# A change to a kernel

A Trainium2 kernel in raw Bass. Each change is traced through the code before it is run; then its result is given, and at the end why.

## The inputs

From the reference program:

~~~python
kernel_name = 'mk_gnn_ffn_d1_gnn_r64_0a989c'
~~~

The reference program's inputs, by name, type and shape:

~~~text
x: float32 [10000, 512]
src: int32 [5000]
dst: int32 [5000]
edge_attr_64: float32 [5000, 64]
L0_gnn_W1: float32 [1088, 512]
L0_gnn_b1: float32 [512]
L0_gnn_W2: float32 [512, 512]
L0_gnn_b2: float32 [512]
L0_gnn_W3: float32 [1024, 512]
L0_gnn_b3: float32 [512]
L0_gnn_W4: float32 [512, 512]
L0_gnn_b4: float32 [512]
L0_gnn_gamma: float32 [512]
L0_gnn_beta: float32 [512]
L0_ffn_W1: float32 [32, 512]
L0_ffn_b1: float32 [32]
L0_ffn_W2: float32 [32, 32]
L0_ffn_b2: float32 [32]
L0_ffn_W3: float32 [512, 32]
L0_ffn_b3: float32 [512]
~~~

## The kernel

This version passes the check below. Parts that the changes do not touch are left out, as marked.

~~~python
import concourse.bass as bass
from concourse import mybir
from contextlib import ExitStack
def gnn_ffn_kernel(
    nc: bass.Bass,
    x: bass.AP,
    src_cols: bass.AP,
    dst: bass.AP,
    dst_cols: bass.AP,
    edge_attr: bass.AP,
    W1: bass.AP,
    b1: bass.AP,
# ... lines 13 to 33 left out
):
# ... lines 35 to 40 left out
    N, D = x.shape
    E = dst.shape[0]
    DE = edge_attr.shape[1]
    H = F_b1.shape[0]
    P = 125
    S = 4
    R = P * S
    KD = D // 128
    KF = 2 * KD + 1
    NE = E // R
# ... lines 51 to 53 left out
    EXP_MAX = 4.0e8
    SPLIT = 112
    HIGH = 2.0 ** 32
    DT = 1.0 / (N - 1)
    G = 4
# ... lines 59 to 66 left out
    with ctx:
# ... lines 68 to 73 left out
        banks = [psum(f"bank{i}") for i in range(8)]
# ... lines 75 to 99 left out
        row_cols = sb("row_cols", [128, 7, KD])
        rule = sb("rule", [KV, NQ])
        fb3 = sb("fb3", [128, KD])
        fb1 = sb("fb1", [128, 1])
        fb2 = sb("fb2", [128, 1])
        fW2 = sb("fW2", [128, 128])
        blocks = sb("blocks", [128, 128])
        groups_before = sb("groups_before", [128, 128])
        M_T = sb("M_T", [H, H])
        M_half = sb("M_half", [128, 128])
        M_full = sb("M_full", [128, 128])
        M_six = sb("M_six", [128, 128])
        M_one = sb("M_one", [128, 128])
        slope = sb("slope", [128, 1])
        bias_half = sb("bias_half", [128, 1])
        bias_full = sb("bias_full", [128, 1])
# ... lines 116 to 118 left out
        y0b3 = sb("y0b3", [128, KD, 2])
# ... lines 120 to 174 left out
        earlier = sb("earlier", [P, P])
# ... lines 176 to 215 left out
        node_staging = sb_in(staged_nodes)("node_staging", [128, 2, KD, D])
# ... lines 217 to 229 left out
        fW1T = sb("fW1T", [128, KD, 128])
        fW3 = sb("fW3", [128, KD, 128])
# ... lines 232 to 257 left out
        for name in (
# ... lines 259 to 262 left out
            "n_staged1 n_staged n_hi n_lo x_in x_in1 x_in2 x_in3 agg_in agg_in1 xs_done xv_done ln_var ln_rstd xf_done "
# ... lines 264 to 266 left out
            "o_set  o_mat_up o_mats o_slope_up o_slope y0_stat y0_guess y0_newton y0_made y0T_up y0T "
# ... lines 268 to 270 left out
            "o_consts_in o_mats_in o_b3_in o_rule_in row_steps row_sides row_newton row0_sum pre_ln pre_newton "
# ... lines 272 to 308 left out
        O_EARLY = 2 + 3 * G + 1
        O_MATS = 2 * G + 3
        O_RULE = 3 * G
        O_SET = 5 + G + G * (G - 1) // 2
# ... lines 313 to 315 left out
        LAST = (4, 5, 0, 1)
# ... lines 317 to 365 left out
        def _(sp):
# ... lines 367 to 378 left out
            for to, of in (
# ... lines 380 to 384 left out
            ):
                sp.dma_start(to, of, allow_slow_non_contiguous=True).then_inc(s["smalls_in"], 16)
# ... lines 387 to 395 left out
            sp.wait_ge(s["o_set"], 5)
            for to, of in (
                [(fb3[:, :], F_b3.rearrange("(k p) -> p k", p=128)), (rule[:, :], node_rule), (row_x[:, :], x[0:1, :])]
                + [(fb1[H * g:H * (g + 1), :], F_b1.rearrange("(h a) -> h a", a=1)) for g in range(G)]
                + [(fb2[H * g:H * (g + 1), :], F_b2.rearrange("(h a) -> h a", a=1)) for g in range(G)]
                + [(fW2[H * g:H * (g + 1), H * g:H * (g + 1)], F_W2T) for g in range(G)]
            ):
                sp.dma_start(to, of, allow_slow_non_contiguous=True).then_inc(s["o_consts_in"], 16)
# ... lines 404 to 435 left out
            for n in range(2):
                sp.dma_start(node_staging[:, n, :, :], node_pieces[n][0]).then_inc(s[("n_staged", "n_staged1")[n]], 16)
            sp.wait_ge(s["layer_up"], 2 * KD * (NE - 1) + KD)
            for g in range(G):
                sp.dma_start(fW1T[:, :, H * g:H * (g + 1)], F_W1T.rearrange("(k p) h -> p k h", p=128),
                             allow_slow_non_contiguous=True).then_inc(s["o_mats_in"], 16)
                sp.dma_start(fW3[:, :, H * g:H * (g + 1)], F_W3.rearrange("(k p) h -> p k h", p=128),
                             allow_slow_non_contiguous=True).then_inc(s["o_mats_in"], 16)
            for part in range(3):
                sp.dma_start(steps_in[H * part:H * (part + 1), :], F_W3T).then_inc(s["o_mats_in"], 16)
# ... lines 446 to 465 left out
            sp.wait_ge(s["row_steps"], 8)
# ... lines 467 to 470 left out
            for g in range(G):
                cols = slice(g * T, (g + 1) * T)
                for to, of, rows_of in ((0, 0, NQ), (NQ, H, KV - H), (NQ + KV - H, NQ, H - NQ - (KV - H))):
                    sp.dma_start(ruleT[H * g + to:H * g + to + rows_of, :], time_rule[of:of + rows_of, cols]).then_inc(s["o_rule_in"], 16)
            sp.wait_ge(s["row_steps"], 18)
# ... lines 476 to 480 left out
            for to, of in enumerate((3, 4, 1, 1, 2)):
                sp.dma_start(steps_in[3 * H + to:3 * H + to + 1, :], b3_parts(of)).then_inc(s["y0_row"], 16)
# ... lines 483 to 527 left out
        def _(pool):
# ... lines 529 to 540 left out
            nc.gpsimd.memset(blocks[:, :], 0.0).then_inc(s["o_set"], 1)
            nc.gpsimd.memset(groups_before[:, :], 0.0).then_inc(s["o_set"], 1)
            nc.gpsimd.memset(fW2[:, :], 0.0).then_inc(s["o_set"], 1)
            nc.gpsimd.memset(V[:, :], 0.0).then_inc(s["o_set"], 1)
            nc.gpsimd.memset(hq[:, :], 0.0).then_inc(s["o_set"], 1)
            pool.wait_ge(s["o_set"], 5)
# ... lines 547 to 572 left out
            def scatter(i, q, first=False, last=False):
# ... lines 574 to 576 left out
                nc.gpsimd.indirect_dma_start(
                    message_sums[:, :], bass.IndirectOffsetOnAxis(ap=(sum_row_last if last else sum_row_i)[:, q:q + 1], axis=0),
                    zsum[0:P, q, :], None, compute_op=ALU.add,
# ... lines 580 to 601 left out
            o_set = 5
            for g in range(G):
                pool.wait_ge(s["o_set"], o_set)
                nc.gpsimd.memset(blocks[H * g:H * (g + 1), H * g:H * (g + 1)], 1.0).then_inc(s["o_set"], 1)
                o_set += 1
                for later in range(g + 1, G):
                    pool.wait_ge(s["o_set"], o_set)
# ... lines 609 to 611 left out
                    ).then_inc(s["o_set"], 1)
                    o_set += 1
            pool.wait_ge(s["o_set"], O_SET)
# ... lines 615 to 622 left out
            def nodes(j, b):
                for q in range(S):
                    n = S * j + q
                    at_x, at_y = has_x(j, q, 6), has(j, q, -5)
                    if at_x or at_y:
# ... lines 628 to 634 left out
                        nc.gpsimd.tensor_scalar(var_eps[:, q, at], mv[:, q, at, 1], EPS, 1.0, ALU.add, ALU.mult).then_inc(s["ln_var"], 1)
# ... lines 636 to 644 left out
                    if has(j, q, -6):
# ... lines 646 to 652 left out
                        nc.gpsimd.tensor_tensor(ob[:, c, w, :], ob[:, c, w, :], yb[:, w, :], ALU.add).then_inc(s["yx_done"], 1)
                    if has(j, q, 2):
# ... lines 655 to 659 left out
                        nc.gpsimd.tensor_tensor(xnb[:, c, w, :], xraw[:, c, w, :], b4_bc[:, :], ALU.add).then_inc(s["xnb_done"], 1)
            run_nodes(pool, nodes)
        @block.scalar
        def _(act):
            def split_high(n, to, of):
                nc.scalar.activation(to, of, ACT.Copy).then_inc(s["split_hi"], 1)
# ... lines 666 to 677 left out
            def rows_rstd(i):
# ... lines 679 to 681 left out
                nc.scalar.activation(e_rstd[:, :], e_lnv[:, :], ACT.Exp, scale=-0.5).then_inc(s["ln_guess"], 1)
# ... lines 683 to 685 left out
            def rows_norm(i, part):
                act.wait_ge(s["newton"], 6 * (i + 1))
                for a in (2 * part, 2 * part + 1):
                    nc.scalar.activation(rows[:, a, :], rows[:, a, :], ACT.Identity, bias=e_shift[:, a:a + 1],
                                         scale=e_rstd[:, a:a + 1]).then_inc(s["rows_normed"], 1)
# ... lines 691 to 710 left out
            def factor(n, m):
                r = tmp[:, m % 2, 0:R]
                act.wait_ge(s["exp_done"], n + 1)
                nc.scalar.activation(r, r, ACT.Square, bias=high_col[:, :], scale=HIGH).then_inc(s["sq_done"], 1)
                act.wait_ge(s["sq_done"], n + 1)
                nc.scalar.activation(r, r, ACT.Ln, bias=half_col[:, :], scale=0.5 / HIGH ** 2).then_inc(s["log_done"], 1)
                act.wait_ge(s["log_done"], n + 1)
                nc.scalar.activation(r, r, ACT.Exp, scale=-1.0).then_inc(s["r_done"], 1)
            def high(n, m, to):
                act.wait_ge(s["m_done"], n + 1)
                nc.scalar.activation(to[:, m, :], tmp[:, 4 + m % 2, 0:R], ACT.Copy).then_inc(s["hi_done"], 1)
# ... lines 722 to 790 left out
            def row_guess(n, at):
                act.wait_ge(s["row_steps"], n)
                nc.scalar.activation(row_s[:, at, 0:1], row_mv[:, at, 1:2], ACT.Ln, bias=eps_col[0:1, :]).then_inc(s["row_steps"], 1)
                act.wait_ge(s["row_steps"], n + 1)
                nc.scalar.activation(row_s[:, at, 1:2], row_s[:, at, 0:1], ACT.Exp, scale=-0.5).then_inc(s["row_steps"], 1)
            def update_weights(n):
                act.wait_ge(s[("n_staged", "n_staged1")[n]], 16)
                nc.scalar.activation(node_pieces[n][1], node_staging[:, n, :, :], ACT.Copy).then_inc(s["n_hi"], 1)
# ... lines 799 to 811 left out
            z_high(NE - 1, 0, at=LAST[0])
            z_high(NE - 1, 1, at=LAST[1])
            for q in range(2, S):
                z_high(NE - 1, q, at=LAST[q])
                sums_out(NE - 1, q - 2, at=LAST[q - 2])
            for q in range(S - 2, S):
                sums_out(NE - 1, q, at=LAST[q])
            act.wait_ge(s["row_steps"], 11)
            nc.scalar.activation(row_cols[:, 3, :], row_cols[:, 2, :], ACT.Exp).then_inc(s["row_steps"], 1)
            act.wait_ge(s["row_steps"], 14)
            nc.scalar.activation(row_cols[:, 5, :], row_cols[:, 4, :], ACT.Ln, bias=two_col[:, :]).then_inc(s["row_steps"], 1)
            act.wait_ge(s["row_steps"], 15)
            nc.scalar.activation(row_cols[:, 5, :], row_cols[:, 5, :], ACT.Exp, scale=-1.0).then_inc(s["row_steps"], 1)
            act.wait_ge(s["o_mats_in"], 16 * O_MATS)
# ... lines 826 to 831 left out
            nc.scalar.activation(rstd[:, :, 0], shift[:, :, 0], ACT.Exp, scale=-0.5).then_inc(s["pre_ln"], 1)
            row_guess(21, 1)
            act.wait_ge(s["pre_newton"], 6)
            for q in range(S):
                nc.scalar.activation(xraw[:, 0, q, :], xraw[:, 0, q, :], ACT.Identity, bias=shift[:, q, 0:1],
                                     scale=rstd[:, q, 0:1]).then_inc(s["xn_done"], 1)
# ... lines 838 to 840 left out
            nc.scalar.activation(y0_s[:, 1:2], y0_s[:, 0:1], ACT.Exp, scale=-0.5).then_inc(s["y0_guess"], 1)
            act.wait_ge(s["o_consts_in"], 16 * O_EARLY)
# ... lines 843 to 848 left out
            def picard(it):
                act.wait_ge(s["q_a"], it + 1)
                nc.scalar.activation(gq[:, :], banks[0][0:H, 0:NQ], ACT.Tanh, bias=fb1[0:H, :]).then_inc(s["q_g"], 1)
# ... lines 852 to 860 left out
            act.wait_ge(s["o_slope"], 3)
            for n in range(len(STAGES) + STAGE_LAG):
                if n < len(STAGES):
                    st, c = STAGES[n]
                    bias = (fb1, bias_half, bias_half, bias_full)[st]
# ... lines 866 to 899 left out
            def nodes(j, b):
                for q in range(S):
# ... lines 902 to 910 left out
                    if has(j, q, 0):
                        act.wait_ge(s["ne_done"], n + 1)
                        nc.scalar.activation(mish[:, k, :], mish[:, k, :], ACT.Square, bias=high_col[:, :],
                                             scale=HIGH).then_inc(s["nq_done"], 1)
                        act.wait_ge(s["nq_done"], n + 1)
                        nc.scalar.activation(mish[:, k, :], mish[:, k, :], ACT.Ln, bias=half_col[:, :],
                                             scale=0.5 / HIGH ** 2).then_inc(s["nl_done"], 1)
                        act.wait_ge(s["nl_done"], n + 1)
                        nc.scalar.activation(mish[:, k, :], mish[:, k, :], ACT.Exp, scale=-1.0).then_inc(s["nr_done"], 1)
                    if has_x(j, q, 5):
# ... lines 921 to 923 left out
                        nc.scalar.activation(xraw[:, c, w, :], xraw[:, c, w, :], ACT.Identity, bias=shift[:, f, 0:1],
                                             scale=rstd[:, f, 0:1]).then_inc(s["xn_done"], 1)
# ... lines 926 to 930 left out
                    if has(j, q, -6):
                        m, w, f = n - 6, (q - 6) % S, (q + 3) % S
                        act.wait_ge(s["yf_done"], m + 1)
                        nc.scalar.activation(yb[:, w, :], yb[:, w, :], ACT.Identity, bias=shift[:, f, 1:2],
                                             scale=rstd[:, f, 1:2]).then_inc(s["yn_done"], 1)
# ... lines 936 to 943 left out
        def _(dve):
# ... lines 945 to 958 left out
            def refine(small, var, chain, count):
                v, r, sq = small
                nc.vector.tensor_scalar(v, var, EPS, None, ALU.add).then_inc(s[chain], 1)
# ... lines 962 to 965 left out
                nc.vector.tensor_scalar(sq, sq, -0.5, 1.5, ALU.mult, ALU.add).then_inc(s[chain], 1)
# ... lines 967 to 1004 left out
            def message2(i, m):
# ... lines 1006 to 1009 left out
                nc.vector.scalar_tensor_tensor(w, banks[m][:, 0:R], b2_col[:, m:m + 1], r, ALU.add,
# ... lines 1011 to 1013 left out
                nc.vector.scalar_tensor_tensor(v, banks[m][:, 0:R], b2_col[:, m:m + 1], w, ALU.add,
                                               ALU.subtract).then_inc(s["m_done"], 1)
            def low(n, m, high, to):
                dve.wait_ge(s["hi_done"], n + 1)
                nc.vector.tensor_tensor(to[:, m, :], tmp[:, 4 + m % 2, 0:R], high[:, m, :].bitcast(f32),
# ... lines 1019 to 1041 left out
            def window(i, z=True, t=True, first=False):
                n = 2 * KD * i + KD - 1
                for q in range(S):
                    if z:
                        z_low(i - 1, q)
# ... lines 1047 to 1049 left out
                    if z and q:
                        row0_add(i - 1, q - 1, first and q == 1)
# ... lines 1052 to 1055 left out
            def layer2(i, z=True, t=True, ahead=True):
# ... lines 1057 to 1061 left out
                for m in range(KD):
# ... lines 1063 to 1065 left out
                    if z and m == 0:
                        row0_add(i - 1, S - 1)
# ... lines 1068 to 1085 left out
            def sum_rows(i):
# ... lines 1087 to 1090 left out
                nc.vector.tensor_reduce(n_earlier[:, :], same_earlier, AX.X, ALU.add).then_inc(s["seg"], 1)
                nc.vector.tensor_scalar(to_spare[:, :], dcol_f[:, :], -1.0, spare_row[:, :], ALU.mult, ALU.add).then_inc(s["seg"], 1)
# ... lines 1093 to 1097 left out
            def sum_rows_out(i):
                if not (isinstance(i, int) and i == 0):
                    dve.wait_ge(s["scattered"], 16 * S * i)
                nc.vector.tensor_tensor(sum_row_i[:, :], sum_row[:, :], dcol_f[:, :], ALU.add).then_inc(s["sumrow_made"], 1)
            def row0_add(i, q, first=False):
                if first:
                    dve.wait_ge(s["table_filled"], 16 * FILLS)
                dve.wait_ge(s["c_out"], S * i + q + 1)
                if not first:
                    wait_apart(dve, s["row0_sum"], S * i + q)
                nc.vector.tensor_tensor(b3_bc[96:P + 1, :], b3_bc[96:P + 1, :], zsum[96:P + 1, q, :], ALU.add).then_inc(s["row0_sum"], 1)
            def z_low(i, q, at=None):
                dve.wait_ge(s["z_hi"], S * i + q + 1)
                bank = banks[4 + q % 2 if at is None else at]
                nc.vector.tensor_tensor(zl[:, q % 2, :], bank[0:P, :], zh[:, q % 2, :].bitcast(f32),
                                        ALU.subtract).then_inc(s["z_lo"], 1)
            for part in range(S):
                rows_stats(0, part)
            rows_aggregate(0)
            rows_factors(0)
            rows_norm(0, 0)
            rows_norm(0, 1)
            for g in range(NT):
                group(0, g, first=True)
                if g == 1:
                    edge_weights(0)
            edge_weights(1)
            dve.wait_ge(s["bias_rows"], 2)
            attr_weights()
            edge_weights(3)
            edge_weights(4)
            layer1(0, seg=False, first=True)
            window(0, z=False)
            layer2(0, z=False)
            layer1(1)
            window(1, first=True)
            layer2(1)
            with dve.Fori(2, NE - 2) as i:
                layer1(i)
                window(i)
                layer2(i)
            layer1(NE - 2)
            window(NE - 2)
            layer2(NE - 2, ahead=False)
            def row_wait(n):
                dve.wait_ge(s["row_steps"], n)
            def update_weights(n):
                _, hi, lo = node_pieces[n]
                dve.wait_ge(s["n_hi"], n + 1)
                nc.vector.tensor_tensor(lo, node_staging[:, n, :, :], hi.bitcast(f32), ALU.subtract).then_inc(s["n_lo"], 1)
            layer1(NE - 1, ahead=False)
            z_low(NE - 2, 0)
            sum_rows_out(NE - 2)
            low(2 * KD * (NE - 1) + KD - 1, KD - 1, h1h, h1l)
            dve.wait_ge(s["o_consts_in"], 16 * O_EARLY)
            nc.vector.bn_stats(row_st[:, 0, :], row_x[:, :]).then_inc(s["row_steps"], 1)
            row_wait(1)
            nc.vector.bn_aggr(row_mv[:, 0, :], row_st[:, 0, :]).then_inc(s["row_steps"], 1)
            z_low(NE - 2, 1)
            row0_add(NE - 2, 0)
            update_weights(0)
            z_low(NE - 2, 2)
            row0_add(NE - 2, 1)
            row_wait(4)
            refine((row_s[:, 0, 2:3], row_s[:, 0, 1:2], row_s[:, 0, 3:4]), row_mv[:, 0, 1:2], "row_newton", 0)
            nc.vector.tensor_scalar(row_norm[:, :], row_x[:, :], row_mv[:, 0, 0:1], row_s[:, 0, 1:2],
                                    ALU.subtract, ALU.mult).then_inc(s["row_steps"], 1)
            z_low(NE - 2, 3)
            row0_add(NE - 2, 2)
            update_weights(1)
            row_wait(5)
            nc.vector.tensor_tensor(row_norm_b4[:, :], row_norm[:, :], b4_bc[0:1, :], ALU.add).then_inc(s["row_sides"], 1)
            n0 = 2 * KD * (NE - 1) + KD
            message2(NE - 1, 0)
            row0_add(NE - 2, S - 1)
            row_wait(6)
            nc.vector.tensor_copy(row_cols[:, 0, :], banks[6][:, 0:KD]).then_inc(s["row_steps"], 1)
            nc.vector.tensor_tensor(row_x_beta[:, :], row_x[:, :], beta_bc[0:1, :], ALU.add).then_inc(s["row_sides"], 1)
            message2(NE - 1, 1)
            low(n0, 0, msgh, msgl)
            shared(NE - 1)
            message2(NE - 1, 2)
            low(n0 + 1, 1, msgh, msgl)
            message2(NE - 1, 3)
            low(n0 + 2, 2, msgh, msgl)
# ... lines 1183 to 1190 stand in the diff
            for to, scale in ((M_half, DT / 2), (M_full, DT), (M_six, DT / 6), (M_one, 1.0)):
                nc.vector.scalar_tensor_tensor(to[:, :], banks[7][:, 0:128], scale, blocks[:, :], ALU.mult,
                                               ALU.mult).then_inc(s["o_mats"], 1)
            dve.wait_ge(s["o_slope_up"], 1)
            nc.vector.tensor_copy(slope[:, :], banks[7][:, 128:129]).then_inc(s["o_slope"], 1)
            dve.wait_ge(s["o_slope"], 1)
# ... lines 1197 to 1221 stand in the diff
                    nc.vector.bn_stats(stats[:, q, 0, :], xraw[:, 0, q, :]).then_inc(s["xs_done"], 1)
            dve.wait_ge(s["xs_done"], S)
            for q in range(S):
                nc.vector.bn_aggr(mv[:, q, 0, :], stats[:, q, 0, :]).then_inc(s["xv_done"], 1)
            nc.vector.memset(zeros[:, :], 0.0).then_inc(s["sums_set"], 1)
            nc.vector.memset(Pex[:, 0:1], 0.0).then_inc(s["sums_set"], 1)
            nc.vector.memset(y0b3_wide[:, :, :], 0.0).then_inc(s["y0_wide"], 1)
            wide = y0b3_wide[:, :, :].rearrange("p k (g c) -> p k g c", c=H)
            dve.wait_ge(s["y0_wide"], 1)
            nc.vector.tensor_copy(wide[:, :, :, NQ + 1], fb3[:, :].unsqueeze(2).to_broadcast([128, KD, G])).then_inc(s["y0_wide"], 1)
            dve.wait_ge(s["pre_ln"], 2)
            refine((var_eps[:, :, 0], rstd[:, :, 0], shift[:, :, 0]), mv[:, :, 0, 1], "pre_newton", 0)
            nc.vector.scalar_tensor_tensor(shift[:, :, 0], mv[:, :, 0, 0], -1.0, rstd[:, :, 0], ALU.mult,
                                           ALU.mult).then_inc(s["pre_newton"], 1)
            row_wait(18)
            nc.vector.tensor_tensor(row_y[:, :], banks[3][0:1, :], row_norm_b4[:, :], ALU.add).then_inc(s["row_steps"], 1)
            row_wait(19)
            nc.vector.bn_stats(row_st[:, 1, :], row_y[:, :]).then_inc(s["row_steps"], 1)
            row_wait(20)
            nc.vector.bn_aggr(row_mv[:, 1, :], row_st[:, 1, :]).then_inc(s["row_steps"], 1)
            row_wait(23)
            refine((row_s[:, 1, 2:3], row_s[:, 1, 1:2], row_s[:, 1, 3:4]), row_mv[:, 1, 1:2], "row_newton", 5)
            nc.vector.tensor_scalar(row_y[:, :], row_y[:, :], row_mv[:, 1, 0:1], row_s[:, 1, 1:2],
                                    ALU.subtract, ALU.mult).then_inc(s["row_steps"], 1)
            row_wait(24)
            nc.vector.tensor_tensor(row_y[:, :], row_y[:, :], gamma_bc[0:1, :], ALU.mult).then_inc(s["row_steps"], 1)
            row_wait(25)
            nc.vector.tensor_tensor(y0_x1[:, :], row_y[:, :], row_x_beta[:, :], ALU.add).then_inc(s["y0_stat"], 1)
            dve.wait_ge(s["y0_stat"], 1)
            nc.vector.bn_stats(y0_st[:, :], y0_x1[:, :]).then_inc(s["y0_stat"], 1)
            dve.wait_ge(s["y0_stat"], 2)
            nc.vector.bn_aggr(y0_mv[:, :], y0_st[:, :]).then_inc(s["y0_stat"], 1)
            dve.wait_ge(s["y0_stat"], 3)
            dve.wait_ge(s["y0_guess"], 2)
            refine((y0_s[:, 2:3], y0_s[:, 1:2], y0_s[:, 3:4]), y0_mv[:, 1:2], "y0_newton", 0)
            nc.vector.tensor_scalar(y0[:, :], y0_x1[:, :], y0_mv[:, 0:1], y0_s[:, 1:2],
                                    ALU.subtract, ALU.mult).then_inc(s["y0_made"], 1)
            dve.wait_ge(s["y0_made"], 1)
            nc.vector.tensor_tensor(y0_beta[:, :], y0[:, :], beta_bc[0:1, :], ALU.add).then_inc(s["y0_made"], 1)
            dve.wait_ge(s["y0T_up"], 1)
            nc.vector.tensor_copy(y0b3[:, :, 0], banks[2][:, 0:KD]).then_inc(s["y0T"], 1)
            dve.wait_ge(s["y0_wide"], 2)
            nc.vector.tensor_copy(wide[:, :, :, NQ], banks[2][:, 0:KD].unsqueeze(2).to_broadcast([128, KD, G])).then_inc(s["y0_wide"], 1)
            dve.wait_ge(s["a_up"], 2)
            nc.vector.tensor_copy(a0[:, :], banks[3][:, 0:1]).then_inc(s["a_made"], 1)
            nc.vector.tensor_copy(V[H:KV, :], banks[4][H:KV, 0:H]).then_inc(s["V_made"], 1)
            four = [v[:, :].rearrange("p (g c) -> p g c", g=G) for v in (V_const, V_guess, V_minus, blocks)]
            def parts_low():
                dve.wait_ge(s["rhs_hi"], 2)
                nc.vector.tensor_tensor(steps_rhs[2 * H:3 * H, :], steps_in[2 * H:3 * H, :],
                                        steps_rhs[2 * H:3 * H, :].bitcast(f32), ALU.subtract).then_inc(s["rhs_lo"], 1)
                nc.vector.tensor_tensor(b3_parts(2).bitcast(f32r), b3_parts(0), b3_parts(1), ALU.subtract).then_inc(s["rhs_lo"], 1)
                dve.wait_ge(s["rhs_hi"], 3)
                nc.vector.tensor_tensor(b3_parts(4).bitcast(f32r), y0_beta[:, :], b3_parts(3), ALU.subtract).then_inc(s["rhs_lo"], 1)
            def x_low(c, w, count):
                dve.wait_ge(s["xt_hi"], count)
                cols = slice(w * P, (w + 1) * P)
                nc.vector.tensor_tensor(xTl[c][:, :, cols], turned_of(4), xTh[c][:, :, cols].bitcast(f32),
                                        ALU.subtract).then_inc(s["xt_lo"], 1)
            def picard(it):
                dve.wait_ge(s["q_v"], it + 1)
                nc.vector.tensor_copy(V[0:NQ, :], banks[2][0:NQ, 0:H]).then_inc(s["V_made"], 1)
            for it in range(S):
                picard(it)
                x_low(0, it, it + 1)
                if it == 0:
                    dve.wait_ge(s["wide_up"], 1)
                    nc.vector.tensor_tensor(four[0], banks[6][:, 0:H].unsqueeze(1).to_broadcast([128, G, H]), four[3],
                                            ALU.mult).then_inc(s["V_wide"], 1)
                    parts_low()
            with dve.Fori(S, PICARD) as it:
                picard(it)
            dve.wait_ge(s["wide_up"], 2)
# ... lines 1295 to 1299 left out
            nc.vector.tensor_tensor(V_guess[:, :], V_guess[:, :], V_const[:, :], ALU.add).then_inc(s["V_wide"], 1)
# ... lines 1301 to 1303 left out
            def running_sum(c):
# ... lines 1305 to 1309 left out
                nc.vector.tensor_tensor_scan(Pex[:, 1 + c * C:1 + (c + 1) * C], zeros[:, :], Ssum[:, c, :],
                                             Pex[:, c * C:c * C + 1], ALU.add, ALU.add).then_inc(s["scan_done"], 1)
            for n in range(NC, len(STAGES) + SUM_LAG):
                if n < len(STAGES):
# ... lines 1314 to 1318 left out
                    nc.vector.tensor_tensor(zst[:, n % 2, :], banks[n % 4][:, 0:C], A_guess[:, c * C:(c + 1) * C],
                                            ALU.add).then_inc(s["st_zs"], 1)
                for m in ((n - SUM_LAG,) if n > NC else range(n - SUM_LAG + 1)):
# ... lines 1322 to 1328 left out
                    elif st < 3:
                        op = nc.vector.scalar_tensor_tensor(S_c, h, 2.0, S_c, ALU.mult, ALU.add)
                    else:
                        op = nc.vector.tensor_tensor(S_c, h, S_c, ALU.add)
# ... lines 1333 to 1336 left out
            def offsets():
# ... lines 1338 to 1340 left out
                nc.vector.tensor_scalar(Pex[:, 0:T], Pex[:, 0:T], off[:, :], DT / 6, ALU.add, ALU.mult).then_inc(s["pg_made"], 1)
# ... lines 1342 to 1345 left out
            def checked_steps():
# ... lines 1347 to 1355 left out
                with dve.If(checked == 0):
                    nc.vector.memset(seq_P[:, :], 0.0).then_inc(s["sq_sum"], 1)
                    nc.vector.tensor_tensor(seq_a[:, :], a0[0:H, :], fb1[0:H, :], ALU.add).then_inc(s["sq_set"], 1)
                    dve.wait_ge(s["sq_set"], 1)
                    dve.wait_ge(s["sq_sum"], 1)
                    with dve.Fori(0, N // C) as b:
                        wait_apart(dve, s["sq_in"], 16 * (b + 1))
                        with dve.Fori(0, C) as i:
                            t = b * C + i
                            nc.vector.tensor_scalar(seq_blk[:, bass.ds(i, 1)], seq_P[:, :], DT / 6, None, ALU.mult).then_inc(s["sq_blk"], 1)
                            nc.vector.tensor_scalar(seq_bias[:, 0:1], seq_t[:, bass.ds(i, 1)], slope[0:H, :], seq_a[:, :],
                                                    ALU.mult, ALU.add).then_inc(s["sq_blk"], 1)
                            dve.wait_ge(s["sq_blk"], 3 * t + 2)
                            nc.vector.tensor_scalar(seq_bias[:, 1:2], slope[0:H, :], DT / 2, seq_bias[:, 0:1],
                                                    ALU.mult, ALU.add).then_inc(s["sq_blk"], 1)
                            nc.vector.tensor_scalar(seq_bias[:, 2:3], slope[0:H, :], DT, seq_bias[:, 0:1],
                                                    ALU.mult, ALU.add).then_inc(s["sq_bias"], 1)
                            dve.wait_ge(s["sq_h"], 4 * t + 4)
                            nc.vector.tensor_tensor(seq_S[:, 0:1], seq_h[:, 1:2], seq_h[:, 2:3], ALU.add).then_inc(s["sq_set"], 1)
                            dve.wait_ge(s["sq_set"], 3 * t + 2)
                            nc.vector.scalar_tensor_tensor(seq_S[:, 1:2], seq_S[:, 0:1], 2.0, seq_h[:, 0:1],
                                                           ALU.mult, ALU.add).then_inc(s["sq_set"], 1)
                            dve.wait_ge(s["sq_set"], 3 * t + 3)
                            nc.vector.tensor_tensor(seq_S[:, 2:3], seq_S[:, 1:2], seq_h[:, 3:4], ALU.add).then_inc(s["sq_set"], 1)
                            dve.wait_ge(s["sq_set"], 3 * t + 4)
                            nc.vector.tensor_tensor(seq_P[:, :], seq_P[:, :], seq_S[:, 2:3], ALU.add).then_inc(s["sq_sum"], 1)
                            dve.wait_ge(s["sq_sum"], t + 2)
            def nodes(j, b):
                for q in range(S):
# ... lines 1385 to 1403 left out
                    if has(j, q, -5):
# ... lines 1405 to 1410 left out
                        nc.vector.tensor_tensor(yb[:, w, :], banks[5 + w % 2][0:P, :], xnb[:, c, w, :], ALU.add).then_inc(s["y_added"], 1)
# ... lines 1412 to 1420 left out
                    if has(j, q, -7):
# ... lines 1422 to 1425 left out
                        nc.vector.tensor_tensor(ob[:, c, w, :], banks[7][0:P, :], ob[:, c, w, :], ALU.add).then_inc(s["o_added"], 1)
# ... lines 1427 to 1436 left out
        def _(pe):
            def product(to, chunks, signal):
                passes = [(l[a], r[b]) for l, r in chunks for a, b in ((0, 0), (0, 1), (1, 0))]
                for m, (l, r) in enumerate(passes):
                    op = nc.tensor.matmul(to, l, r, start=(m == 0), stop=(m == len(passes) - 1))
                op.then_inc(signal, 1)
            def turn(to, of, signal=None):
                op = nc.tensor.transpose(to, of, ident[0:P, 0:P])
                if signal is not None:
                    op.then_inc(signal, 1)
            def group(i, g, first=False):
# ... lines 1448 to 1459 left out
                for k in range(KD):
                    of = rows[:, g, k * 128:(k + 1) * 128] if g < 2 * S else attr[:, k, :]
                    to = bank[:, k * 128:k * 128 + P] if g < 2 * S else bank[:, k * P:(k + 1) * P]
                    turn(to, of, s["groups_up"] if k == KD - 1 else None)
            def layer1(i, first=False):
                pe.wait_ge(s["group_lo"], NT * (i + 1))
                if first:
                    pe.wait_ge(s["split_lo"], PIECE_LO[2])
                for m in range(KD):
                    cols = slice(m * 128, (m + 1) * 128)
                    if not first:
                        pe.wait_ge(s["m_done"], 2 * KD * i + m - 3)
                    passes = [(l[:, k, cols], r[:, k, :]) for k in range(2 * KD) for l, r in ((W1h, fTh), (W1h, fTl), (W1l, fTh))]
                    passes += [(W1h[:, 2 * KD, cols], fTh[:, 2 * KD, :]),
                               (W1l[0:BIAS_LO + 1, 2 * KD, cols], fTl[0:BIAS_LO + 1, 2 * KD, :])]
                    for n, (l, r) in enumerate(passes):
                        op = nc.tensor.matmul(banks[m][:, 0:R], l, r, start=(n == 0), stop=(n == len(passes) - 1))
                    op.then_inc(s["layer_up"], 1)
            def layer2_part(i, m):
                cols = slice(m * 128, (m + 1) * 128)
                pe.wait_ge(s["m_done"], 2 * KD * i + KD + m - 3)
                product(banks[m][:, 0:R],
                        [((W2h[:, k, cols], W2l[:, k, cols]), (h1h[:, k, :], h1l[:, k, :])) for k in range(KD)],
                        s["layer_up"])
            def messages(i, q, first=False):
                n = S * i + q
                cols = slice(q * P, (q + 1) * P)
                if not (first and q < 2):
                    pe.wait_ge(s["c_out"], n - 1)
                product(banks[4 + q % 2][0:P, :],
                        [((msgh[:, k, cols], msgl[:, k, cols]), (W3h[:, k, :], W3l[:, k, :])) for k in range(KD)],
                        s["z_up"])
            def combine(i, q, at=None):
                pe.wait_ge(s["z_lo"], S * i + q + 1)
                pe.wait_ge(s["same_made"], (S + 1) * (i + 1))
                bank = banks[4 + q % 2 if at is None else at][0:P + 1, :]
                nc.tensor.matmul(bank, same[:, q, :], zh[:, q % 2, :], start=True, stop=False)
                nc.tensor.matmul(bank, same[:, q, :], zl[:, q % 2, :], start=False, stop=True).then_inc(s["c_up"], 1)
            def window(i, z=True, t=True, first=False):
                if z:
                    pe.wait_ge(s["lo_done"], 2 * KD * i)
                for q in range(S):
                    if z:
                        messages(i - 1, q, first)
                        if q:
                            combine(i - 1, q - 1)
                    if t:
                        group(i + 1, 2 * q)
                        group(i + 1, 2 * q + 1)
            def layer2(i, z=True, t=True):
                pe.wait_ge(s["lo_done"], 2 * KD * i + KD)
                for m in range(KD):
                    layer2_part(i, m)
                    if m == 0:
                        if t:
                            group(i + 1, 2 * S)
                        if z:
                            combine(i - 1, S - 1)
            pe.wait_ge(s["diag_made"], 3)
            for g in range(NT):
                group(0, g, first=True)
            layer1(0, first=True)
            window(0, z=False)
            pe.wait_ge(s["split_lo"], PIECE_LO[4])
            layer2(0, z=False)
            layer1(1)
            window(1, first=True)
            layer2(1)
            with pe.Fori(2, NE - 1) as i:
                layer1(i)
                window(i)
                layer2(i)
            def to_columns(of, one, bank, wait_for):
                pe.wait_ge(*wait_for)
                for k in range(KD):
                    op = nc.tensor.matmul(banks[bank][:, k:k + 1], of[:, k * 128:(k + 1) * 128], one, start=True, stop=True)
                op.then_inc(s["row_steps"], 1)
            layer1(NE - 1)
            window(NE - 1, t=False)
# ... lines 1539 to 1559 stand in the diff
                    if k == 0 and q < 2:
                        pe.wait_ge(s["c_out"], S * (NE - 2) + 3 + q)
                    elif k == 0:
                        pe.wait_ge(s["m_done"], 2 * KD * NE - KD + q - 1)
                    cols = slice(q * P, (q + 1) * P)
                    for n, (l, r) in enumerate(((msgh, W3h), (msgh, W3l), (msgl, W3h))):
                        op = nc.tensor.matmul(banks[LAST[q]][0:P, :], l[:, k, cols], r[:, k, :], start=(k == 0 and n == 0),
# ... lines 1567 to 1576 stand in the diff
                op = nc.tensor.matmul(banks[3][0:1, :], row_cols[:, 6, k:k + 1], node_staging[:, 1, k, :],
                                      start=(k == 0), stop=(k == KD - 1))
            op.then_inc(s["row_steps"], 1)
            pe.wait_ge(s["y0_made"], 1)
            for k in range(KD):
                op = nc.tensor.matmul(banks[2][:, k:k + 1], y0[:, k * 128:(k + 1) * 128], one_col[0:1, :], start=True, stop=True)
            op.then_inc(s["y0T_up"], 1)
            pe.wait_ge(s["y0T"], 2)
            for k in range(KD):
                op = nc.tensor.matmul(banks[3][:, 0:1], fW1T[:, k, :], y0b3[:, k, 0:1], start=(k == 0), stop=(k == KD - 1))
            op.then_inc(s["a_up"], 1)
            for k in range(KD):
                op = nc.tensor.matmul(banks[4][H:KV, 0:H], y0b3[:, k, :], fW1T[:, k, 0:H], start=(k == 0), stop=(k == KD - 1))
            op.then_inc(s["a_up"], 1)
            pe.wait_ge(s["o_mats"], 5)
            pe.wait_ge(s["o_slope"], 3)
            def turn_tile(bank, of, done):
                for k in range(KD):
                    turn(banks[bank][:, k * 128:k * 128 + P], of[:, k * 128:(k + 1) * 128], s[done] if k == KD - 1 else None)
            def picard(it):
                wait_apart(pe, s["V_made"], it + 1)
                nc.tensor.matmul(banks[0][0:H, 0:NQ], V[0:KV, :], rule[:, :], start=True, stop=True).then_inc(s["q_a"], 1)
                wait_apart(pe, s["q_g"], it + 1)
                nc.tensor.matmul(banks[1][0:H, 0:G * NQ].rearrange("h (g c) -> h g c", g=G), fW2[0:H, 0:H],
                                 gq[:, :].unsqueeze(1).to_broadcast([H, G, NQ]), start=True, stop=True).then_inc(s["q_w"], 1)
                wait_apart(pe, s["q_h"], it + 1)
                nc.tensor.matmul(banks[2][0:NQ, 0:H], hq[:, 0:NQ], M_T[:, :], start=True, stop=True).then_inc(s["q_v"], 1)
            for it in range(S):
                picard(it)
                if it == 0:
                    pe.wait_ge(s["y0_wide"], 3)
                    for k in range(KD):
                        op = nc.tensor.matmul(banks[6][:, 0:H], y0b3_wide[:, k, :], fW1T[:, k, 0:H], start=(k == 0), stop=(k == KD - 1))
                    op.then_inc(s["wide_up"], 1)
                pe.wait_ge(s["xn_done"], it + 1)
                if it:
                    pe.wait_ge(s["xt_lo"], it)
                turn_tile(4, xraw[:, 0, it, :], "xt_up")
            with pe.Fori(S, PICARD) as it:
                picard(it)
            pe.wait_ge(s["V_wide"], 1)
            nc.tensor.matmul(banks[6][:, 0:H], hq[:, :], M_T[:, :], start=True, stop=True).then_inc(s["wide_up"], 1)
            pe.wait_ge(s["o_rule_in"], 16 * O_RULE)
            pe.wait_ge(s["V_wide"], 4)
            for c in range(NC):
                if c >= 4:
                    pe.wait_ge(s["ag_out"], c - 3)
                nc.tensor.matmul(banks[(5, 6, 7, 3)[c % 4]][:, 0:C], V_guess[:, :], ruleT[:, c * C:(c + 1) * C],
                                 start=True, stop=True).then_inc(s["ag_up"], 1)
            for n in range(len(STAGES) + STAGE_LAG):
                if NC <= n < len(STAGES):
                    st, c = STAGES[n]
                    pe.wait_ge(s["st_h"], n - NC + 1)
                    if n >= NC + 4:
                        pe.wait_ge(s["st_zs"], n - NC - 3)
                    elif n == NC:
                        pe.wait_ge(s["ag_out"], NC)
                    nc.tensor.matmul(banks[n % 4][:, 0:C], (M_full if st == 3 else M_half)[:, :], hst[:, c, :],
                                     start=True, stop=True).then_inc(s["st_z"], 1)
                if n >= STAGE_LAG:
                    m = n - STAGE_LAG
                    pe.wait_ge(s["st_g"], m + 1)
                    if m >= 3:
                        pe.wait_ge(s["st_h"], m - 2)
                    else:
                        pe.wait_ge(s["ag_out"], (1, 2, 3)[m] if m else NC)
                    nc.tensor.matmul(banks[5 + m % 3][:, 0:C], fW2[:, :], gst[:, m % 4, :], start=True,
                                     stop=True).then_inc(s["st_x"], 1)
            def offsets():
                pe.wait_ge(s["scan_done"], NC)
                pe.wait_ge(s["st_h"], len(STAGES))
                nc.tensor.matmul(banks[7][:, 0:1], groups_before[:, :], Pex[:, T:T + 1], start=True, stop=True).then_inc(s["of_up"], 1)
            def deviation(c):
# ... lines 1650 to 1654 left out
                nc.tensor.matmul(banks[5 + c % 3][:, 0:C], M_one[:, :], Pex[:, cols], start=True, stop=False)
                nc.tensor.matmul(banks[5 + c % 3][:, 0:C], V_minus[:, :], ruleT[:, cols], start=False, stop=True).then_inc(s["an_up"], 1)
            def checked_steps():
# ... lines 1658 to 1661 left out
                with pe.If(checked == 0):
                    with pe.Fori(0, N) as t:
                        wait_apart(pe, s["sq_sum"], t + 1)
                        for st in range(4):
                            if st == 0:
                                nc.tensor.matmul(banks[7][0:H, 0:1], M_six[0:H, 0:H], seq_P[:, :], start=True, stop=True).then_inc(s["sq_pre"], 1)
                            else:
                                wait_apart(pe, s["sq_h"], 4 * t + st)
                                nc.tensor.matmul(banks[7][0:H, 0:1], M_six[0:H, 0:H], seq_P[:, :], start=True, stop=False)
                                nc.tensor.matmul(banks[7][0:H, 0:1], (M_full if st == 3 else M_half)[0:H, 0:H],
# ... lines 1672 to 1777 left out
~~~

## The check

Each version is built for the chip and then run in the instruction-level simulator with its race detector on. The run must end, and the outputs must be finite and agree with the reference within bounds. A version can fail by a data race, a semaphore race, a deadlock, NaN or inf, wrong values, a read of memory that it has not written, or a refusal by the build. The simulator fills memory that was never written with NaN and refuses most reads of bytes that still belong to an earlier tile.

## Change 1, to the kernel above

~~~diff
--- before.py
+++ after.py
@@ -1183,8 +1183,27 @@
             low(n0 + 3, 3, msgh, msgl)
             sum_rows(NE - 1)
             nc.vector.tensor_tensor(sum_row_last[:, :], sum_row[:, :], dcol_f[:, :], ALU.add).then_inc(s["sumrow_made"], 1)
+            z_low(NE - 1, 0, LAST[0])
+            z_low(NE - 1, 1, LAST[1])
+            for q in range(2, S):
+                z_low(NE - 1, q, LAST[q])
+                row0_add(NE - 1, q - 2)
+            for q in range(S - 2, S):
+                row0_add(NE - 1, q)
             row_wait(8)
             nc.vector.tensor_copy(row_cols[:, 1, :], banks[6][:, 8:8 + KD]).then_inc(s["row_steps"], 1)
+            row_wait(10)
+            nc.vector.tensor_tensor(row_cols[:, 2, :], banks[2][:, 0:KD], row_cols[:, 1, :], ALU.add).then_inc(s["row_steps"], 1)
+            row_wait(12)
+            nc.vector.tensor_scalar(row_cols[:, 3, :], row_cols[:, 3, :], EXP_MAX, None, ALU.min).then_inc(s["row_steps"], 1)
+            row_wait(13)
+            nc.vector.scalar_tensor_tensor(row_cols[:, 4, :], row_cols[:, 3, :], 2.0, row_cols[:, 3, :], ALU.add,
+                                           ALU.mult).then_inc(s["row_steps"], 1)
+            row_wait(14)
+            nc.vector.tensor_tensor(row_cols[:, 6, :], row_cols[:, 2, :], row_cols[:, 4, :], ALU.mult).then_inc(s["row_sides"], 1)
+            row_wait(16)
+            dve.wait_ge(s["row_sides"], 3)
+            nc.vector.tensor_tensor(row_cols[:, 6, :], row_cols[:, 6, :], row_cols[:, 5, :], ALU.mult).then_inc(s["row_steps"], 1)
             dve.wait_ge(s["o_mat_up"], 1)
             dve.wait_ge(s["o_set"], O_SET)
             nc.vector.tensor_copy(M_T[:, :], banks[7][0:H, 0:H]).then_inc(s["o_mats"], 1)
@@ -1197,25 +1216,6 @@
             nc.vector.tensor_scalar(bias_half[:, :], slope[:, :], DT / 2, fb1[:, :], ALU.mult, ALU.add).then_inc(s["o_slope"], 1)
             nc.vector.tensor_scalar(bias_full[:, :], slope[:, :], DT, fb1[:, :], ALU.mult, ALU.add).then_inc(s["o_slope"], 1)
             nc.vector.tensor_copy(y0b3[:, :, 1], fb3[:, :]).then_inc(s["y0T"], 1)
-            z_low(NE - 1, 0, LAST[0])
-            z_low(NE - 1, 1, LAST[1])
-            for q in range(2, S):
-                z_low(NE - 1, q, LAST[q])
-                row0_add(NE - 1, q - 2)
-            for q in range(S - 2, S):
-                row0_add(NE - 1, q)
-            row_wait(10)
-            nc.vector.tensor_tensor(row_cols[:, 2, :], banks[2][:, 0:KD], row_cols[:, 1, :], ALU.add).then_inc(s["row_steps"], 1)
-            row_wait(12)
-            nc.vector.tensor_scalar(row_cols[:, 3, :], row_cols[:, 3, :], EXP_MAX, None, ALU.min).then_inc(s["row_steps"], 1)
-            row_wait(13)
-            nc.vector.scalar_tensor_tensor(row_cols[:, 4, :], row_cols[:, 3, :], 2.0, row_cols[:, 3, :], ALU.add,
-                                           ALU.mult).then_inc(s["row_steps"], 1)
-            row_wait(14)
-            nc.vector.tensor_tensor(row_cols[:, 6, :], row_cols[:, 2, :], row_cols[:, 4, :], ALU.mult).then_inc(s["row_sides"], 1)
-            row_wait(16)
-            dve.wait_ge(s["row_sides"], 3)
-            nc.vector.tensor_tensor(row_cols[:, 6, :], row_cols[:, 6, :], row_cols[:, 5, :], ALU.mult).then_inc(s["row_steps"], 1)
             for h in range(2):
                 dve.wait_ge(s[X_IN[0][h]], 32)
                 for q in (2 * h, 2 * h + 1):
@@ -1539,21 +1539,6 @@
             pe.wait_ge(s["group_lo"], NT * NE)
             to_columns(row_norm, one_col[0:1, :], 6, (s["row_steps"], 5))
             layer2(NE - 1, t=False)
-            pe.wait_ge(s["o_mats_in"], 16 * O_MATS)
-            for k in range(KD):
-                op = nc.tensor.matmul(banks[7][:, 0:128], fW3[:, k, :], fW1T[:, k, :], start=(k == 0), stop=(k == KD - 1))
-            op.then_inc(s["o_mat_up"], 1)
-            pe.wait_ge(s["o_consts_in"], 16 * O_EARLY)
-            for k in range(KD):
-                op = nc.tensor.matmul(banks[7][:, 128:129], fW1T[:, k, :], fb3[:, k:k + 1], start=(k == 0), stop=(k == KD - 1))
-            op.then_inc(s["o_slope_up"], 1)
-            pe.wait_ge(s["row_steps"], 7)
-            pe.wait_ge(s["n_staged"], 16)
-            for m in range(KD):
-                for k in range(KD):
-                    op = nc.tensor.matmul(banks[6][:, 8 + m:9 + m], node_staging[:, 0, k, m * 128:(m + 1) * 128],
-                                          row_cols[:, 0, k:k + 1], start=(k == 0), stop=(k == KD - 1))
-            op.then_inc(s["row_steps"], 1)
             for k in range(KD):
                 pe.wait_ge(s["lo_done"], 2 * KD * NE - KD + k + 1)
                 for q in range(S):
@@ -1567,10 +1552,32 @@
                                               stop=(k == KD - 1 and n == 2))
                     if k == KD - 1:
                         op.then_inc(s["z_up"], 1)
-            for q in range(S):
-                combine(NE - 1, q, LAST[q])
+            pe.wait_ge(s["row_steps"], 7)
+            pe.wait_ge(s["n_staged"], 16)
+            def row_part(m):
+                for k in range(KD):
+                    op = nc.tensor.matmul(banks[6][:, 8 + m:9 + m], node_staging[:, 0, k, m * 128:(m + 1) * 128],
+                                          row_cols[:, 0, k:k + 1], start=(k == 0), stop=(k == KD - 1))
+                if m == KD - 1:
+                    op.then_inc(s["row_steps"], 1)
+            row_part(0)
+            row_part(1)
+            combine(NE - 1, 0, LAST[0])
+            row_part(2)
+            combine(NE - 1, 1, LAST[1])
+            row_part(3)
+            combine(NE - 1, 2, LAST[2])
+            combine(NE - 1, 3, LAST[3])
             pe.wait_ge(s["row0_sum"], S * NE)
             to_columns(b3_bc[96:P + 1, :], ident[96:P + 1, P:P + 1], 2, (s["row_steps"], 9))
+            pe.wait_ge(s["o_mats_in"], 16 * O_MATS)
+            for k in range(KD):
+                op = nc.tensor.matmul(banks[7][:, 0:128], fW3[:, k, :], fW1T[:, k, :], start=(k == 0), stop=(k == KD - 1))
+            op.then_inc(s["o_mat_up"], 1)
+            pe.wait_ge(s["o_consts_in"], 16 * O_EARLY)
+            for k in range(KD):
+                op = nc.tensor.matmul(banks[7][:, 128:129], fW1T[:, k, :], fb3[:, k:k + 1], start=(k == 0), stop=(k == KD - 1))
+            op.then_inc(s["o_slope_up"], 1)
             pe.wait_ge(s["row_steps"], 17)
             pe.wait_ge(s["n_staged1"], 16)
             for k in range(KD):
~~~

### Trace

1. The hunks, in the diff's order.
 - DVE, first hunk: the last four `z_low`/`row0_add` steps (banks 4, 5, 0, 1; `zl`, `b3_bc`) move ahead of `row_wait(8)`. The `row_cols` chain (`row_steps` 10 to 17, `row_sides`, bank 2) moves ahead of the `o_mat_up` wait and the bank 7 reads.
 - DVE, second hunk: the same lines are deleted from after the `y0b3[:, :, 1]` copy.
 - PE, third hunk: deleted before the last messages are the bank 7 products (columns 0:128 with `o_mat_up`, column 128 with `o_slope_up`) and the bank 6 columns 8.. product (`row_steps` 8).
 - PE, fourth hunk: the bank 6 product becomes `row_part(0..3)`, interleaved with `combine`. The bank 7 products move to after `to_columns(b3_bc…)`.

2. `row_steps` by hand. DVE makes 1 and 2, `row_guess` 3 and 4, `row_norm` 5, `to_columns` into bank 6 makes 6, and the `row_cols[:, 0]` copy makes 7. PE waits for 7. `row_part(3)` has m == KD-1 with KD = 4 (the four `message2` calls and h1 chunks agree), so it makes 8. DVE `row_wait(8)` and its copy make 9. `to_columns` waits for 9 and makes 10, DVE 11, ACT 12, DVE 13 and 14, ACT 15 and 16, DVE 17, PE 18. Each wait has one possible last increment, because the next producer waits for the value before it. No semaphore race shows here.

3. Can the new order deadlock? PE issues the messages with `z_up`, waits for `row_steps` 7 (DVE, before `sum_rows(NE - 1)`), then runs `row_part(0)`, `row_part(1)` and `combine(0)`, which waits for `z_lo`. DVE reaches `z_low(NE - 1, 0)` without first needing 8. ACT runs `z_high` for 0, 1, 2, then `sums_out(0)`. DVE follows with `z_low(2)`, `row0_add(0)`, `z_low(3)`, `row0_add(1)`, and then the last two. PE combines 0, 1, 2, 3, none of which waits for a `row0_add`. `row0_sum` reaches S*NE after the fourth, `row_wait(8)` is already met, 9 follows, and `to_columns` goes. ACT waits for 11 only after its `sums_out`. No cycle is visible.

4. Can the later chain deadlock? DVE stays in `row_wait(10)` to `row_wait(16)` and needs ACT's 12, 15 and 16, which ACT gives before it waits for `o_mats_in`. PE, after 10, runs the bank 7 products. They need `o_mats_in` and `o_consts_in`, DMAs whose printed SP waits are `o_set` and `layer_up`, both met earlier. PE then waits for 17. That closes.

5. Bank 6. DVE reads `banks[6][:, 0:KD]` and increments to 7, and PE waits for 7 before it writes columns 8... DVE reads columns 8:12 after 8, which the last matmul of `row_part(3)` raises. By the Trainium skill's TensorE page matmuls complete in program order, so the earlier parts are done too. Each column's group finishes before the next opens, so `start=True` clears no open partial sum. Combines between them write banks 4, 5 and 0, different banks. Bank 6 is clean.

6. Bank 2. `to_columns` writes columns 0:KD after 9. DVE reads after 10. Later bank 2 work on PE waits for `y0_made`, a DVE increment behind that read. Clean.

7. Bank 7, producer side. PE now issues four matmuls into `banks[7][:, 0:128]`, with `op.then_inc(s["o_mat_up"], 1)`. It then does `pe.wait_ge(s["o_consts_in"], 16 * O_EARLY)` and four matmuls into `banks[7][:, 128:129]`, with `op.then_inc(s["o_slope_up"], 1)`. Nothing in between waits for a DVE read of bank 7.

8. Bank 7, consumer side. DVE does `dve.wait_ge(s["o_mat_up"], 1)`, `dve.wait_ge(s["o_set"], O_SET)`, then reads `banks[7][0:H, 0:H]` into `M_T` and reads `banks[7][:, 0:128]` four times for `M_half` through `M_one`. Only after that comes `dve.wait_ge(s["o_slope_up"], 1)`. Question: what orders the column 128 matmuls against these five reads?

9. Before the change, the answer was `row_wait(8)`. PE raised `row_steps` to 8 after both bank 7 products, and DVE passed `row_wait(8)` before its first bank 7 read. So the slope matmuls were always complete. After the change, 8 comes from `row_part(3)`, ahead of both bank 7 products, and that cover is gone.

10. Do other DVE waits replace it? `row_wait(10)` is met by `to_columns`, issued before the bank 7 products. Values 12, 15 and 16 come from ACT, whose inputs are DVE's 11 and 14. `row_sides` is DVE's own. `o_set` comes from the Pool engine. The next PE increment of `row_steps` is 18, far later. `o_mat_up` covers only the first group. Nothing found orders the `banks[7][:, 128:129]` writes with the DVE reads.

11. Does the different column save it? The Trainium skill's PSUM page says that a TensorE write and a VectorE read in one bank and quadrant collide even on disjoint columns, and that guarding must be by bank and quadrant. The slope matmul covers all 128 partitions, so it shares quadrants with `M_T` and `M_half`. In a likely run DVE arrives late, after the long 10 to 17 chain, so real overlap may not happen. The ordering is still missing, since PE could be held at `o_consts_in` or simply be slow. In fact `o_consts_in` was observed by DVE long before, so only matmul progress is uncertain.

12. A second use of the lost cover is on SP. `sp.wait_ge(s["row_steps"], 8)` used to imply that `fW3` and `fW1T` had been read by the bank 7 products. It now passes before those reads. The transfers just behind it and the placement of `ruleT` and `fW3` are in lines left out, so whether any bytes overlap cannot be settled. If they do, it is another unordered write and read.

13. Remaining reads. PE's picard waits for `o_mats` 5 and `o_slope` 3, so `M_T` and the biases exist. `y0b3[:, :, 1]` still raises `y0T` before PE needs 2. `row_cols[:, 6]` is complete at 17 before PE reads it. Values look right if no race occurs.

14. Weighing. No deadlock, wrong count or illegal operand is found. The fault is the bank 7 pair: PE's slope matmuls against DVE's `M_T`/`M_half` reads, ordered before only through `row_steps` 8. A race detector that tests ordering by bank should report it on every schedule; one that needs actual overlap in time could miss it. The forecast is a data race on PSUM bank 7.

Verdict before the run: it fails with a data race (chance of passing: 17 in 100).

### Result

The version failed with a data race.

~~~text
PsumBankConflict: PSUM bank conflict (core 0): DVE READ(bank7) and the earlier PE WRITE(bank7) both use PSUM bank 7, partitions 0-31, and nothing orders them: the earlier instruction is PE instruction #2472 and engine DVE is only synchronized with PE instructions through #2468.
Prior Instruction I-7143 :  PE Matmult out=[dt.float32@bank7_set+128:[[512, 128], [1, 1]]] in=[dt.float32@fb3_set+3:[[4, 128], [1, 1]], dt.float32@fW1T_set+384:[[512, 128], [1, 128]]] start_tensor_calc=False stop_tensor_calc=True tile_size=(128, 128) tile_position=(0, 0)  update:S[o_slope_up]++1
Current Instruction I-4531 : DVE TensorCopy wait:S[o_set]>=15 out=[dt.float32@M_T_set:[[32, 32], [1, 32]]] in=[dt.float32@bank7_set:[[512, 32], [1, 32]]]  update:S[o_mats]++1
~~~

## Trying a fix

Steps 8 to 10 found it: DVE's `M_T` copy, I-4531, reads bank 7 with PE ordered only through #2468, while the last slope matmul, I-7143, is PE #2472. The wait on `o_slope_up` must precede all five matrix reads; moving it keeps the new PE order.

~~~diff
--- before.py
+++ after.py
@@ -1206,4 +1206,5 @@
             nc.vector.tensor_tensor(row_cols[:, 6, :], row_cols[:, 6, :], row_cols[:, 5, :], ALU.mult).then_inc(s["row_steps"], 1)
             dve.wait_ge(s["o_mat_up"], 1)
+            dve.wait_ge(s["o_slope_up"], 1)
             dve.wait_ge(s["o_set"], O_SET)
             nc.vector.tensor_copy(M_T[:, :], banks[7][0:H, 0:H]).then_inc(s["o_mats"], 1)
@@ -1211,5 +1212,4 @@
                 nc.vector.scalar_tensor_tensor(to[:, :], banks[7][:, 0:128], scale, blocks[:, :], ALU.mult,
                                                ALU.mult).then_inc(s["o_mats"], 1)
-            dve.wait_ge(s["o_slope_up"], 1)
             nc.vector.tensor_copy(slope[:, :], banks[7][:, 128:129]).then_inc(s["o_slope"], 1)
             dve.wait_ge(s["o_slope"], 1)
~~~

The last slope matmul raises `o_slope_up`, and PE reaches it without any wait on the five DVE reads, so every bank 7 write now precedes them and no cycle arises. No count changes. The remaining risk is SP's `row_steps` 8, which no longer covers the reads of `fW3` and `fW1T`; a transfer in left-out lines could overlap them. Still, a pass is expected. Chance of passing: 85 in 100.

The patched version passed the check.

The run confirms that `o_slope_up`, waited for before the `M_T` copy, closes the bank 7 pair; the patched version was not run on a chip. The patch cures the fault, keeps the new PE order, and gives up only an overlap that the bank rule forbids. "every bank 7 write now precedes them" is false: `offsets` writes bank 7 later. The forecast's SP doubt rested on left-out lines.

## Why change 1 failed

The deciding rule is in the message: same bank, same partitions, nothing orders them. The Trainium skill's PSUM page agrees: bank and quadrant count, and disjoint columns do not help. Before the change, `row_wait(8)` protected the reads, because PE raised `row_steps` to 8 after both bank 7 products.

On a chip an overlap would raise `PSUM_COLLISION` and spoil reads. It needs DVE to reach its bank 7 reads before the slope matmuls end.

The trace in hindsight. The forecast was right. Steps 8 to 10 decided it.
Step 5 is false in "Combines between them write banks 4, 5 and 0": only `combine` 0 and 1 stand between row parts, so banks 4 and 5; bank 0 comes after `row_part(3)`.
Step 11 is false in "PE could be held at `o_consts_in`", as it then half corrects: PE's wait for `row_steps` 7 follows DVE's own wait for `16 * O_EARLY`.
Step 12 rested on left-out lines. The patched version keeps that SP wait and the same PE order, and its run reported no race there. Step 4's view of SP also rested partly on left-out lines. The pass settles the deadlock doubts of steps 3 and 4 for the simulator.

To carry over. When a semaphore increment moves ahead of PE products that it used to follow, check every access by another engine to the PSUM bank and quadrants of those products: it must be ordered, before or after, against each of their writes there, including writes to columns that the access does not touch.
